# A change to a kernel

A Trainium2 kernel in raw Bass. Each change is traced through the code before it is run; then its result is given, and at the end why.

## The inputs

From the reference program:

~~~python
kernel_name = 'mk_gnn_preln_d1_gnn_r64_ae5e61'
~~~

The reference program's inputs, by name, type and shape:

~~~text
x: float32 [50000, 256]
src: int32 [75000]
dst: int32 [75000]
L0_gnn_Wq: float32 [256, 256]
L0_gnn_Wk: float32 [256, 256]
L0_gnn_Wv: float32 [256, 256]
L0_gnn_Wo_w: float32 [256, 256]
L0_gnn_Wo_b: float32 [256]
L0_gnn_ln1_g: float32 [256]
L0_gnn_ln1_b: float32 [256]
L0_gnn_ln2_g: float32 [256]
L0_gnn_ln2_b: float32 [256]
L0_gnn_ffn_w1: float32 [256, 512]
L0_gnn_ffn_b1: float32 [512]
L0_gnn_ffn_w2: float32 [512, 256]
L0_gnn_ffn_b2: float32 [256]
~~~

## The kernel

This version passes the check below. Parts that the changes do not touch are left out, as marked.

~~~python
from contextlib import ExitStack
import concourse.bass as bass
from concourse import mybir
P = 128
FEAT = 256
HEADS = 8
HEAD = FEAT // HEADS
HID = 512
KH = FEAT // P
HM = HID // P
GT = 4
SGT = 8
SGN = SGT * P
QS = FEAT + HEADS
# ... lines 15 to 29 left out
def program(nc, x, src, dst, Wq, Wk, Wv, Wo, Wo_b, g1, b1, g2, b2, W1, fb1, W2, fb2, out):
    N = x.shape[0]
    E = src.shape[0]
    SG = -(-N // SGN)
    T = SG * SGT
    T0 = T - SGT
    LAP = SG * SGN - N
    NB = -(-T // P)
    NT = NB * P
    W = E // P + 4
    assert T + SGT <= NT and N < 65535 and N >= SGN and T0 * P < 32768 * 4
    qs_d = nc.dram_tensor("qs_table", [N, QS], fp32).ap()
    kv_d = nc.dram_tensor("kv_table", [N, 2 * FEAT], fp32).ap()
# ... lines 43 to 46 left out
    with outer:
        keep = lambda n, s, d=fp32: outer.enter_context(nc.sbuf_tensor(n, s, d))
        ident = keep("ident", [P, P])
        colf = keep("colf", [P, P])
        idx_src = keep("idx_src", [P, NT], u32)
        idx_dst = keep("idx_dst", [P, NT], u32)
        slot_dst = keep("slot_dst", [P, NT])
        tile_row = keep("tile_row", [P, NT])
        sself = keep("sself", [P, T, HEADS])
        rstd_all = keep("rstd_all", [P, T])
        nbias_all = keep("nbias_all", [P, T])
# ... lines 58 to 64 stand in the diff
        b1col = keep("b1col", [P, KH])
        with ExitStack() as early:
            wqkv = [early.enter_context(nc.sbuf_tensor(f"wqkv{k}", [P, KH, 3 * FEAT], fp32r)) for k in range(2)]
# ... lines 68 to 71 left out
def tensors(nc, stack):
    return (lambda n, s, d=fp32: stack.enter_context(nc.sbuf_tensor(n, s, d)),
            lambda n, s, d=fp32: stack.enter_context(nc.psum_tensor(n, s, d)),
            lambda n: stack.enter_context(nc.semaphore(n)))
def prepare(nc, env):
    (x, src, dst, ident, colf, idx_src, idx_dst, slot_dst, flag, vec, hb1, b1col, ep_src, ep_dst) = (
        env[k] for k in "x src dst ident colf idx_src idx_dst slot_dst flag vec hb1 b1col ep_src ep_dst".split())
    N, E, T, T0, LAP, NB, NT, W = (env[k] for k in "N E T T0 LAP NB NT W".split())
    PADS = (W + 1) * P - E
# ... lines 81 to 87 stand in the diff
        padd = sb("padd", [1, PADS], i32)
        pads = sb("pads", [1, PADS], i32)
        coli = sb("coli", [P, P], i32)
# ... lines 91 to 93 left out
        rowf = env["tile_row"]
# ... lines 95 to 106 left out
        first = sb("first", [P, 1])
# ... lines 108 to 121 left out
        vb = sb("vb", [P, NB, WIN])
        mi = sb("mi", [P, NB, WIN], i32)
        vi = sb("vi", [P, NB, WIN], i32)
# ... lines 125 to 130 stand in the diff
        vecs = sem("vectors_loaded")
        consts = sem("constants_made")
        wiped = sem("windows_wiped")
        padded = sem("edges_padded")
        edges = sem("edges_loaded")
        own = sem("dve_own")
        cmp_ready = sem("compare_ready")
        coarse_ready = sem("coarse_ready")
# ... lines 139 to 157 left out
            sp.dma_start(dn[:, :], ep_dst[1:W * P + 1].rearrange("(p c) -> p c", p=P)).then_inc(edges, 16)
            sp.dma_start(se[:, :], ep_src[0:W * P].rearrange("(p c) -> p c", p=P)).then_inc(edges, 16)
        @block.scalar
# ... lines 161 to 171 stand in the diff
            nc.gpsimd.memset(pads[:, :], PAD_SRC).then_inc(consts, 1)
            nc.gpsimd.memset(ident[:, :], 0.0)
            nc.gpsimd.memset(ones[:, :], 1.0)
# ... lines 175 to 179 left out
            nc.gpsimd.affine_select(out=ident[:, :], in_=ident[:, :], compare_op=ALU.not_equal, fill=1.0,
# ... lines 181 to 202 left out
        def _(pe):
            pe.wait_ge(cmp_ready, 1)
            pe.wait_ge(consts, 2)
            for h in range(2):
                for k in range(NB):
# ... lines 208 to 213 stand in the diff
            pe.wait_ge(consts, 3)
            for q, buf in enumerate((va, vb)):
                for k in range(NB):
                    tr = nc.tensor.transpose(pt[q][:, k * P:(k + 1) * P], buf[:, k, 0:P], ident[:, :])
            tr.then_inc(slots_turned, 1)
        @block.vector
        def _(v):
            done = [0]
            def seq(ins):
                done[0] += 1
                ins.then_inc(own, 1)
                v.wait_ge(own, done[0])
            v.wait_ge(consts, 2)
            seq(nc.vector.tensor_copy(colf[:, :], coli[:, :]))
# ... lines 228 to 237 left out
            seq(nc.vector.tensor_copy(first[:, :], de[:, 0:1]))
            seq(nc.vector.tensor_scalar(cmpm[:, 0, :], rowf[:, :], first[:, 0:1], None, ALU.is_gt))
            seq(nc.vector.tensor_scalar(rowl[:, :], rowf[:, :], float(P), None, ALU.add))
            nc.vector.tensor_scalar(cmpm[:, 1, :], rowl[:, :], first[:, 0:1], None, ALU.is_gt).then_inc(cmp_ready, 1)
# ... lines 242 to 248 left out
            seq(nc.vector.tensor_scalar(coarse[:, :], pc[:, 0:2 * NB], -1.0, 0.0, ALU.add, ALU.max))
# ... lines 250 to 264 left out
            seq(nc.vector.tensor_tensor(cnt[:, 0:NB], start[:, 1, :], start[:, 0, :], ALU.subtract))
# ... lines 266 to 268 left out
            seq(nc.vector.tensor_scalar(tot[:, 0:1], pc[0:1, 64:65], float(P * W), None, ALU.is_equal))
            seq(nc.vector.tensor_scalar(tot[:, 1:2], pc[0:1, 65:66], float(N), None, ALU.is_equal))
            seq(nc.vector.tensor_scalar(tot[:, 2:3], pc[0:1, 66:67], 0.0, None, ALU.is_equal))
# ... lines 272 to 280 stand in the diff
            v.wait_ge(win_loaded, 16 * 6 * NB)
            seq(nc.vector.tensor_tensor(dl[:, :, :], wdst[:, :, :], bp[:, 0, :].unsqueeze(2).broadcast_to([P, NB, WIN]), ALU.subtract))
# ... lines 283 to 292 left out
            seq(nc.vector.tensor_tensor(vb[:, :, :], dl[:, :, :], off[:, :].unsqueeze(2).broadcast_to([P, NB, WIN]), ALU.add))
# ... lines 294 to 313 left out
            nc.vector.tensor_copy(idx_src[:, :], pt[0][:, 0:NT])
            seq(nc.vector.tensor_copy(slot_dst[:, :], pt[1][:, 0:NT]))
# ... lines 316 to 318 left out
def inverse_deviation(nc, v, own, base, stat, tmp, tmpi, rstd, nbias):
# ... lines 320 to 322 left out
    nc.vector.tensor_tensor(diff, mean_e, mean_o, ALU.subtract).then_inc(own, 1)
# ... lines 324 to 343 left out
def project(nc, env):
    x, qs_d, kv_d, ident, sself, rstd_all, nbias_all, wqkv = (
        env[k] for k in "x qs_d kv_d ident sself rstd_all nbias_all wqkv".split())
    N, SG = env["N"], env["SG"]
    with ExitStack() as stack:
        sb, ps, sem = tensors(nc, stack)
# ... lines 350 to 360 left out
        tp = [ps(f"tp{k}", [P, 512]) for k in range(KH)]
# ... lines 362 to 369 left out
        h_ready = sem("h_ready")
# ... lines 371 to 380 left out
        def rows(i, b):
            first = (N - SGN) if isinstance(i, int) and i == SG - 1 else i * SGN
            return bass.ds(first + b * GT * P, GT * P)
        def every(eng, body):
            body(0)
            with eng.Fori(1, SG - 1) as i:
                body(i)
            body(SG - 1)
        @block.sync
        def _(sp):
            def load(i, b):
                if not (isinstance(i, int) and i == 0):
                    sp.wait_ge(h_ready, 2 * i + b - 1)
                sp.dma_start(xg[b][:, :, :], x[rows(i, b), :].rearrange("(j p) c -> p j c", p=P)).then_inc(x_loaded[b], 16)
            def store(i, b):
                sp.wait_ge(score_ready, 2 * i + b + 1)
                sp.dma_start(qs_d[rows(i, b), :].rearrange("(j p) c -> p j c", p=P), qs[b][:, :, :]).then_inc(qs_stored[b], 16)
                sp.wait_ge(kv_ready, GT * (2 * i + b + 1))
                sp.dma_start(kv_d[rows(i, b), :].rearrange("(j p) c -> p j c", p=P), kv[b][:, :, :]).then_inc(kv_stored[b], 16)
# ... lines 400 to 424 left out
        def _(v):
            def norm(i, b, t):
# ... lines 427 to 432 left out
                if not (isinstance(i, int) and i == 0):
                    v.wait_ge(h_ready, g - 1)
# ... lines 435 to 437 left out
                nc.vector.tensor_copy(nbias_all[:, bass.ds(t, GT)], nbias[b][:, :]).then_inc(norm_ready, 1)
            def low(i, b):
                g = 2 * i + b
                for k in range(KH):
                    v.wait_ge(hi_ready, KH * g + k + 1)
                    nc.vector.tensor_tensor(ht[b][1][:, k, :], tp[k][:, :], ht[b][0][:, k, :].bitcast(fp32),
                                            ALU.subtract).then_inc(lo_ready, 1)
# ... lines 445 to 455 left out
            def body(i):
                final = isinstance(i, int) and i == SG - 1
                for b in range(2):
                    if not (final and b == 1):
                        low(*((i, 1) if b == 0 else (i + 1, 0)))
                    if not final:
                        norm(i + 1, b, SGT * (i + 1) + GT * b)
                    scores(i, b, SGT * i + GT * b)
# ... lines 464 to 468 left out
        def _(act):
            def make_h(i, b):
                g = 2 * i + b
                act.wait_ge(norm_ready, g + 1)
                if not (isinstance(i, int) and i == 0):
                    act.wait_ge(turned, KH * (g - 1))
# ... lines 475 to 477 left out
                ins.then_inc(h_ready, 1)
            def high(i, b):
# ... lines 480 to 482 left out
                for k in range(KH):
                    act.wait_ge(turned, KH * g + k + 1)
                    nc.scalar.activation(ht[b][0][:, k, :], tp[k][:, :], ACT.Copy).then_inc(hi_ready, 1)
            def stage(i, b):
# ... lines 487 to 490 left out
                for j in range(GT):
                    act.wait_ge(projected, GT * g + j + 1)
                    nc.scalar.activation(kv[b][:, j, :], kvp[j][:, :], ACT.Copy).then_inc(kv_ready, 1)
                    if j % 2:
                        nc.scalar.activation(qs[b][:, j - 1:j + 1, 0:FEAT], qp[j // 2][:, :, :], ACT.Copy).then_inc(q_ready, 1)
            def body(i):
                final = isinstance(i, int) and i == SG - 1
                for b in range(2):
                    if not (final and b == 1):
                        high(*((i, 1) if b == 0 else (i + 1, 0)))
                    if not final:
                        make_h(i + 1, b)
                    stage(i, b)
# ... lines 504 to 508 left out
        def _(pe):
            def turn(i, b):
                g = 2 * i + b
                pe.wait_ge(h_ready, g + 1)
                for k in range(KH):
                    if not (isinstance(i, int) and i == 0 and b == 0):
                        pe.wait_ge(lo_ready, KH * (g - 1) + k + 1)
# ... lines 516 to 518 left out
            def multiply(i, b):
                g = 2 * i + b
                pe.wait_ge(lo_ready, KH * (g + 1))
                for j in range(GT):
# ... lines 523 to 527 left out
                    for k in range(KH):
                        for a, w in ((0, 0), (0, 1), (1, 0)):
                            lhs = ht[b][a][:, k, j * P:(j + 1) * P]
                            nc.tensor.matmul(qp[j // 2][:, j % 2, :], lhs, wqkv[w][:, k, 0:FEAT], start=n == 0, stop=n == 5)
                            mm = nc.tensor.matmul(kvp[j][:, :], lhs, wqkv[w][:, k, FEAT:3 * FEAT], start=n == 0, stop=n == 5)
                            n += 1
                    mm.then_inc(projected, 1)
            def body(i):
                for b in range(2):
                    if isinstance(i, int) and i == 0 and b == 0:
                        turn(0, 0)
                    nxt = (i, 1) if b == 0 else (i + 1, 0)
                    if not (isinstance(i, int) and i == SG - 1 and b == 1):
                        turn(*nxt)
                    multiply(i, b)
            every(pe, body)
def general(nc, env):
    (ident, colf, tile_row, idx_src, idx_dst, slot_dst, sself, flag, qs_d, kv_d, ep_src, ep_dst, agg_d) = (
        env[k] for k in "ident colf tile_row idx_src idx_dst slot_dst sself flag qs_d kv_d ep_src ep_dst agg_d".split())
    N, E, T, T0, LAP = (env[k] for k in "N E T T0 LAP".split())
    C = -(-E // P)
    with ExitStack() as stack:
        sb, ps, sem = tensors(nc, stack)
# ... lines 551 to 597 left out
        def walk(eng, chunk, before=None, after=None):
# ... lines 599 to 608 left out
        def _(sp):
            need = sp.value_load(flag[0:1, 0:1], min_val=0, max_val=1)
            with sp.If(need > 0):
# ... lines 612 to 623 left out
                sp.dma_start(kv_d[:, FEAT:2 * FEAT], agg_d).then_inc(rewritten, 16)
# ... lines 625 to 660 left out
        def _(pe):
            need = pe.value_load(flag[0:1, 0:1], min_val=0, max_val=1)
            with pe.If(need > 0):
                def chunk(s, t, c, second):
# ... lines 665 to 670 left out
                    else:
                        pe.wait_ge(hot_ready, n + 1)
                        nc.tensor.transpose(otp[:, 0:P], ehot[:, :], ident[:, :]).then_inc(hot_turned, 1)
# ... lines 674 to 679 left out
        def _(v):
            need = v.value_load(flag[0:1, 0:1], min_val=0, max_val=1)
            with v.If(need > 0):
                def before(t):
                    v.wait_ge(tile_own, TILE_STEPS * t + 1)
                    nc.vector.tensor_copy(base[:, :], tile_row[:, bass.ds(t, 1)]).then_inc(tile_own, 1)
                def chunk(s, t, c, second):
# ... lines 687 to 690 left out
                    nc.vector.tensor_tensor(rel[:, :], ids[:, 1:2], base[:, :], ALU.subtract).then_inc(own, 1)
# ... lines 692 to 694 left out
                    if not second:
                        nc.vector.tensor_scalar(ehot[:, :], colf[:, :], rel[:, 0:1], None, ALU.is_equal).then_inc(own, 1)
# ... lines 697 to 699 left out
                        nc.vector.tensor_tensor(spread[:, :, :], ehot[:, :].unsqueeze(1).broadcast_to([P, HEADS, P]),
                                                pos[:, :].unsqueeze(2).broadcast_to([P, HEADS, P]), ALU.mult).then_inc(spread_ready, 1)
# ... lines 702 to 708 left out
                    else:
                        nc.vector.tensor_scalar(ehot[:, :], colf[:, :], rel[:, 0:1], None, ALU.is_equal).then_inc(hot_ready, 1)
# ... lines 711 to 714 left out
                        nc.vector.tensor_tensor(score[:, :], score[:, :], mep[:, 0:HEADS], ALU.subtract).then_inc(own, 1)
# ... lines 716 to 718 left out
                        nc.vector.tensor_tensor(wm[:, 0:FEAT].rearrange("p (h d) -> p h d", d=HEAD),
                                                ekv[:, FEAT:2 * FEAT].rearrange("p (h d) -> p h d", d=HEAD),
                                                wm[:, FEAT:QS].unsqueeze(2).broadcast_to([P, HEADS, HEAD]), ALU.mult).then_inc(wm_ready, 1)
# ... lines 722 to 725 left out
                def after(t, row):
# ... lines 727 to 732 left out
                    nc.vector.tensor_tensor(res[:, :].rearrange("p (h d) -> p h d", d=HEAD),
                                            acc[:, 0:FEAT].rearrange("p (h d) -> p h d", d=HEAD),
                                            inv[:, :].unsqueeze(2).broadcast_to([P, HEADS, HEAD]), ALU.mult).then_inc(res_ready, 1)
                    v.wait_ge(res_ready, t + 1)
                    nc.vector.memset(gmax[:, :], 0.0)
                    nc.vector.memset(acc[:, :], 0.0).then_inc(tile_own, 1)
                nc.vector.memset(gmax[:, :], 0.0)
# ... lines 740 to 748 stand in the diff
    with ExitStack() as stack:
        sb, ps, sem = tensors(nc, stack)
        isrc = sb("isrc", [P, SGT], u32)
        idst = sb("idst", [P, SGT], u32)
        qg = sb("qg", [P, SGT, QS])
        kvg = sb("kvg", [P, SGT, 2 * FEAT])
        qk = sb("qk", [P, SGT, FEAT])
        tin = sb("tin", [P, 4, SGT, HEADS])
# ... lines 757 to 767 left out
        pslot = sb("pslot", [P, SGT, HEADS])
        sel = sb("sel", [P, SGT, 2, HEADS])
        hot = sb("hot", [P, SGT, P])
        msg = sb("msg", [P, SGT, FEAT])
        alone = sb("alone", [P, 3, SGT, HEADS])
        pself = sb("pself", [P, SGT, HEADS])
# ... lines 774 to 777 left out
        hres = sb("hres", [P, GT, FEAT])
        agg = sb("agg", [P, GT, FEAT])
        at = [sb(f"at{k}", [P, KH, GT * P], fp32r) for k in range(2)]
        mid = sb("mid", [P, GT, FEAT])
# ... lines 782 to 788 stand in the diff
        tmpi = [sb(f"tmpi_of{k}", [P, GT], i32) for k in range(2)]
        rstd = [sb(f"rstd_of{k}", [P, GT]) for k in range(2)]
        nbias = [sb(f"nbias_of{k}", [P, GT]) for k in range(2)]
        tp = [ps(f"tq{k}", [P, 512]) for k in range(KH)]
        segp = [ps(f"segp{k}", [P, 2, FEAT]) for k in range(2)]
        yp = [ps(f"yp{k}", [P, 2, FEAT]) for k in range(2)]
        hp = ps("hp", [P, 512])
        ap = ps("ap", [P, 512])
        chunk_bank = [hp, tp[0], tp[1], hp]
# ... lines 798 to 812 left out
        msg_ready = sem("messages_ready")
# ... lines 814 to 816 left out
        h_ready = sem("h_again")
# ... lines 818 to 821 left out
        agg_ready = sem("agg_ready")
        agg_turned = sem("agg_turned")
        at_hi = sem("at_high")
        at_lo = sem("at_low")
# ... lines 826 to 840 stand in the diff
        fin_ready = sem("out_ready")
        block = stack.enter_context(nc.Block())
        ATT = 21
        def is_first(i, b=0):
            return isinstance(i, int) and i == 0 and b == 0
        def is_last(i):
            return isinstance(i, int) and i == SG - 1
        def before(i, b):
            return (i, 0, 2 * i) if b else (i - 1, 1, 2 * i - 1)
        def every(eng, body):
            body(0)
            with eng.Fori(1, SG - 1) as i:
                body(i)
            body(SG - 1)
        def rows(i, b):
            first = (N - SGN) if is_last(i) else i * SGN
            return bass.ds(first + b * GT * P, GT * P)
        @block.sync
        def _(sp):
            def load(i, b):
                g = 2 * i + b
                if not (isinstance(i, int) and i == 0):
                    sp.wait_ge(h_ready, g - 1)
                    sp.wait_ge(xb_ready, g - 1)
                sp.dma_start(xg[b][:, :, :], x[rows(i, b), :].rearrange("(j p) c -> p j c", p=P)).then_inc(x_loaded[b], 16)
                if not (isinstance(i, int) and i == 0):
                    sp.wait_ge(agg_ready, 2 * (g - 1))
                sp.dma_start(vrow[b][:, :, :], kv_d[rows(i, b), FEAT:2 * FEAT].rearrange("(j p) c -> p j c", p=P)).then_inc(v_loaded[b], 16)
            def store(i, b):
                sp.wait_ge(fin_ready, 2 * i + b + 1)
                sp.dma_start(out[rows(i, b), :].rearrange("(j p) c -> p j c", p=P), fin[b][:, :, :]).then_inc(stored[b], 16)
            for b in range(2):
# ... lines 873 to 887 stand in the diff
            store(SG - 2, 1)
            for b in range(2):
                sp.wait_ge(stored[b], 16 * SG)
            store(SG - 1, 0)
            store(SG - 1, 1)
            for b in range(2):
                sp.wait_ge(stored[b], 16 * (SG + 1))
# ... lines 895 to 902 stand in the diff
                        bounds_check=top_row, oob_is_err=False).then_inc(gathered, 16)
                    nc.gpsimd.indirect_dma_start(
                        out=kvg[:, t, :], out_offset=None, in_=kv_d,
                        in_offset=bass.IndirectOffsetOnAxis(ap=isrc[:, t:t + 1], axis=0),
                        bounds_check=top_row, oob_is_err=False).then_inc(gathered, 16)
            def weigh_own(i, b):
                pool.wait_ge(v_loaded[b], 16 * (i + 1))
                pool.wait_ge(pself_ready, i + 1)
# ... lines 911 to 961 stand in the diff
                g = 2 * i + b
                act.wait_ge(nrm_ready, g + 1)
                act.wait_ge(x_loaded[b], 16 * (i + 1))
                if not is_first(i, b):
                    act.wait_ge(mid_sum, 2 * g)
                for j in range(GT):
                    ins = nc.scalar.activation(hres[:, j, :], xg[b][:, j, :], ACT.Relu, bias=nrm[b][:, 1, j:j + 1],
                                               scale=nrm[b][:, 0, j:j + 1])
                ins.then_inc(h_ready, 1)
            def gelus(gp, first):
# ... lines 972 to 982 stand in the diff
                    act.wait_ge(agg_turned, KH * g + k + 1)
                    if not is_first(i, b) and k == 0:
                        act.wait_ge(wo_done, 2 * g)
                    nc.scalar.activation(at[0][:, k, :], tp[k][:, :], ACT.Copy).then_inc(at_hi, 1)
# ... lines 987 to 990 left out
            def norm1(i, b):
                act.wait_ge(n1_own, (LN_STEPS + 1) * (2 * i + b + 1))
                for j in range(GT):
                    ins = nc.scalar.activation(mid[:, j, :], mid[:, j, :], ACT.Identity, bias=nbias[0][:, j:j + 1], scale=rstd[0][:, j:j + 1])
                ins.then_inc(z1_ready, 1)
            def mid_high(i, b):
                g = 2 * i + b
                for k in range(KH):
# ... lines 999 to 1005 stand in the diff
                    ins = nc.scalar.activation(fin[bp][:, j, :], fin[bp][:, j, :], ACT.Identity, bias=nbias[1][:, j:j + 1], scale=rstd[1][:, j:j + 1])
                ins.then_inc(z2_ready, 1)
            exps(0)
            h_again(0, 0)
            def body(i):
                for b in range(2):
                    _, bp, gp = before(i, b)
                    if not is_first(i, b):
                        gelus(gp, is_first(i))
                    agg_high(i, b)
                    if b == 1 and not is_last(i):
                        exps(i + 1)
                    norm1(i, b)
                    mid_high(i, b)
                    if not is_first(i, b):
                        norm2(gp, bp)
                    if b == 0:
                        h_again(i, 1)
                    elif not is_last(i):
                        h_again(i + 1, 0)
            every(act, body)
# ... lines 1027 to 1029 left out
        def _(v):
            def stage_norm(i, b):
                g = 2 * i + b
                if not (isinstance(i, int) and i == 0):
                    v.wait_ge(h_ready, g - 1)
                nc.vector.tensor_copy(nrm[b][:, 0, :], rstd_all[:, bass.ds(SGT * i + GT * b, GT)])
                nc.vector.tensor_copy(nrm[b][:, 1, :], nbias_all[:, bass.ds(SGT * i + GT * b, GT)]).then_inc(nrm_ready, 1)
            def att_scores(i):
                v.wait_ge(gathered, 16 * 2 * SGT * (i + 1))
                if not is_first(i):
# ... lines 1040 to 1046 left out
            def att_max(i):
# ... lines 1048 to 1054 left out
                nc.vector.tensor_scalar(alone[:, 0, :, :], sself[:, bass.ds(SGT * i, SGT), :], 0.0, None, ALU.min).then_inc(att_own, 1)
# ... lines 1056 to 1062 left out
                nc.vector.tensor_tensor(less[:, 1, :], own_t[:, :], top[:, :], ALU.subtract).then_inc(less_ready, 1)
# ... lines 1064 to 1084 left out
            def att_messages(i):
# ... lines 1086 to 1093 left out
                for t in range(SGT):
                    nc.vector.tensor_scalar(hot[:, t, :], colf[:, :], tin[:, 2, t, 0:1], None, ALU.is_equal)
                nc.vector.tensor_copy(isrc[:, :], idx_src[:, bass.ds(SGT * i + SGT, SGT)])
                nc.vector.tensor_copy(idst[:, :], idx_dst[:, bass.ds(SGT * i + SGT, SGT)])
                v.wait_ge(att_own, c + 1)
                nc.vector.tensor_tensor(
                    msg[:, :, :].rearrange("p t (h d) -> p t h d", d=HEAD),
                    kvg[:, :, FEAT:2 * FEAT].rearrange("p t (h d) -> p t h d", d=HEAD),
                    pslot[:, :, :].unsqueeze(3).broadcast_to([P, SGT, HEADS, HEAD]), ALU.mult).then_inc(msg_ready, 1)
            def att_own_weights(i):
# ... lines 1104 to 1110 left out
                if not is_first(i):
                    v.wait_ge(vself_ready, 2 * i)
                nc.vector.tensor_tensor(pself[:, :, :], alone[:, 2, :, :], got[:, :, 0, :], ALU.add).then_inc(pself_ready, 1)
            def sum_agg(i, b):
                g = 2 * i + b
                v.wait_ge(vself_ready, g + 1)
                if not is_first(i, b):
                    v.wait_ge(agg_turned, KH * g)
                for k in range(2):
                    v.wait_ge(seg_done, 2 * g + k + 1)
                    nc.vector.tensor_tensor(agg[:, 2 * k:2 * k + 2, :], segp[k][:, :, :], vrow[b][:, 2 * k:2 * k + 2, :], ALU.add).then_inc(agg_ready, 1)
            def agg_low(i, b):
                g = 2 * i + b
                for k in range(KH):
                    v.wait_ge(at_hi, KH * g + k + 1)
                    nc.vector.tensor_tensor(at[1][:, k, :], tp[k][:, :], at[0][:, k, :].bitcast(fp32), ALU.subtract).then_inc(at_lo, 1)
            def sum_mid(i, b):
                g = 2 * i + b
# ... lines 1129 to 1138 stand in the diff
                ins.then_inc(n1_own, 1)
                v.wait_ge(n1_own, (LN_STEPS + 1) * g + 1)
                inverse_deviation(nc, v, n1_own, (LN_STEPS + 1) * g + 1, stat[0], tmp[0], tmpi[0], rstd[0][:, :], nbias[0][:, :])
# ... lines 1142 to 1155 stand in the diff
                for k in range(2):
                    v.wait_ge(ffn_done, 2 * gp + k + 1)
                    nc.vector.tensor_tensor(fin[bp][:, 2 * k:2 * k + 2, :], yp[k][:, :, :], res2[bp][:, 2 * k:2 * k + 2, :], ALU.add).then_inc(fin_sum, 1)
            def finish_group(ip, bp, gp):
                v.wait_ge(fin_sum, 2 * gp + 2)
# ... lines 1161 to 1163 left out
                c = (LN_STEPS + 2) * gp
                v.wait_ge(n2_own, c + 1)
                inverse_deviation(nc, v, n2_own, c + 1, stat[1], tmp[1], tmpi[1], rstd[1][:, :], nbias[1][:, :])
                v.wait_ge(z2_ready, gp + 1)
                nc.vector.tensor_tensor(fin[bp][:, :, :], fin[bp][:, :, :], vec[:, G2, :].unsqueeze(1).broadcast_to([P, GT, FEAT]),
                                        ALU.mult).then_inc(n2_own, 1)
                v.wait_ge(n2_own, c + LN_STEPS + 2)
                v.wait_ge(xb_ready, gp + 1)
                nc.vector.tensor_tensor(fin[bp][:, :, :], fin[bp][:, :, :], xb[bp][:, :, :], ALU.add).then_inc(fin_ready, 1)
# ... lines 1173 to 1175 left out
            nc.vector.tensor_copy(isrc[:, :], idx_src[:, 0:SGT])
            nc.vector.tensor_copy(idst[:, :], idx_dst[:, 0:SGT])
# ... lines 1178 to 1185 left out
            def body(i):
                for b in range(2):
                    ip, bp, gp = before(i, b)
                    if b == 0:
                        stage_norm(i, 1)
                    elif not is_last(i):
                        stage_norm(i + 1, 0)
                    attend = b == 1 and not is_last(i)
                    sum_agg(i, b)
                    agg_low(i, b)
                    if attend:
                        att_max(i + 1)
                    sum_mid(i, b)
                    if attend:
                        att_weights(i + 1)
                    scale_mid(i, b)
                    if attend:
                        att_messages(i + 1)
                    if not is_first(i, b):
                        sum_fin(ip, bp, gp)
                    mid_low(i, b)
                    if not is_first(i, b):
                        finish_group(ip, bp, gp)
                    if b == 0 and not is_last(i):
                        att_scores(i + 1)
                    if attend:
                        att_own_weights(i + 1)
            every(v, body)
# ... lines 1214 to 1216 left out
        def _(pe):
            def product(out_ap, pairs):
                n = 0
                for lhs, rhs in pairs:
                    for a, c in ((0, 0), (0, 1), (1, 0)):
                        mm = nc.tensor.matmul(out_ap, lhs[a], rhs[c], start=n == 0, stop=n == 3 * len(pairs) - 1)
                        n += 1
                return mm
            def turn_scores(i):
                pe.wait_ge(tin_ready, i + 1)
                if not is_first(i):
                    pe.wait_ge(pself_ready, i)
                for k in range(3):
                    tr = nc.tensor.transpose(ap[:, k * P:(k + 1) * P], tin[:, k:k + 2, :, :].rearrange("p k t h -> p (k t h)"), ident[:, :])
                tr.then_inc(tin_turned, 1)
            def turn_weights(i):
                pe.wait_ge(tback_ready, i + 1)
                for k in range(3):
                    tr = nc.tensor.transpose(ap[:, k * SH:k * SH + P], tback[:, k, :], ident[:, :])
                tr.then_inc(tback_turned, 1)
            def select_loops(i):
                pe.wait_ge(msg_ready, i + 1)
                for t in range(SGT):
                    mm = nc.tensor.matmul(ap[:, 256 + 16 * t:272 + 16 * t], hot[:, t, :],
                                          sel[:, t, :, :].rearrange("p s h -> p (s h)"), start=True, stop=True)
                mm.then_inc(sel_turned, 1)
            def segments(i, b):
                g = 2 * i + b
# ... lines 1245 to 1251 stand in the diff
            def turn_agg(i, b):
                g = 2 * i + b
                pe.wait_ge(agg_ready, 2 * g + 2)
                if not is_first(i, b):
                    pe.wait_ge(gelu_done, HM * g - 1)
                for k in range(KH):
                    for j in range(GT):
                        tr = nc.tensor.transpose(tp[k][:, j * P:(j + 1) * P], agg[:, j, k * P:(k + 1) * P], ident[:, :])
                    tr.then_inc(agg_turned, 1)
            def project_out(i, b):
# ... lines 1262 to 1276 stand in the diff
                        tr = nc.tensor.transpose(tp[k][:, j * P:(j + 1) * P], mid[:, j, k * P:(k + 1) * P], ident[:, :])
                    tr.then_inc(mid_turned, 1)
            def hidden(gp, first):
                pe.wait_ge(ot_lo, KH * (gp + 1))
                for m in range(HM):
                    if m == 3:
                        pe.wait_ge(gelu_done, HM * gp + 1)
                    elif m == 0 and not first:
                        pe.wait_ge(gelu_done, HM * gp)
# ... lines 1286 to 1299 stand in the diff
            def body(i):
                for b in range(2):
                    ip, bp, gp = before(i, b)
                    attend = b == 1 and not is_last(i)
# ... lines 1304 to 1326 stand in the diff
    import numpy as np
    import concourse.bacc as bacc
# ... lines 1329 to 1340 left out
~~~

## The check

Each version is built for the chip and then run in the instruction-level simulator with its race detector on. The run must end, and the outputs must be finite and agree with the reference within bounds. A version can fail by a data race, a semaphore race, a deadlock, NaN or inf, wrong values, a read of memory that it has not written, or a refusal by the build. The simulator fills memory that was never written with NaN and refuses most reads of bytes that still belong to an earlier tile.

## Change 1, to the kernel above

~~~diff
--- before.py
+++ after.py
@@ -58,7 +58,7 @@
         flag = keep("flag", [1, 1], i32)
         wo = [keep(f"wo{k}", [P, KH, FEAT], fp32r) for k in range(2)]
         w1 = [keep(f"w1{k}", [P, KH, HID], fp32r) for k in range(2)]
-        w2 = [keep(f"w2{k}", [P, HM, FEAT], fp32r) for k in range(2)]
+        w2 = keep("w2", [P, HM, FEAT])
         vec = keep("vec", [P, 6, FEAT])
         WOB, G1, B1, G2, B2, FB2 = range(6)
         hb1 = keep("hb1", [P, HM])
@@ -81,7 +81,7 @@
     SPLIT = next(d for d in range(16, 0, -1) if E % d == 0)
     weights = [(env["Wq"], env["wqkv"], 0, FEAT), (env["Wk"], env["wqkv"], FEAT, FEAT),
                (env["Wv"], env["wqkv"], 2 * FEAT, FEAT), (env["Wo"], env["wo"], 0, FEAT),
-               (env["W1"], env["w1"], 0, HID), (env["W2"], env["w2"], 0, FEAT)]
+               (env["W1"], env["w1"], 0, HID)]
     with ExitStack() as stack:
         sb, ps, sem = tensors(nc, stack)
         raw = [sb(f"raw{i}", [P, w.shape[0] // P, w.shape[1]]) for i, (w, _, _, _) in enumerate(weights)]
@@ -125,6 +125,8 @@
         vo = sb("vo", [P, NB, WIN], i32)
         hole = sb("hole", [P, NB, WIN], i32)
         tot = sb("tot", [1, 4])
+        g1col = sb("g1col", [P, KH])
+        bias_ready = sem("hidden_bias_ready")
         pc = ps("pc", [P, 512])
         pt = [ps("pt0", [P, 512]), ps("pt1", [P, 512])]
         loaded = sem("weights_loaded")
@@ -161,11 +163,13 @@
         def _(act):
             for i, (w, _, _, _) in enumerate(weights):
                 act.dma_start(raw[i][:, :, :], w.rearrange("(k p) n -> p k n", p=P)).then_inc(loaded, 16)
+            act.dma_start(env["w2"][:, :, :], env["W2"].rearrange("(k p) n -> p k n", p=P)).then_inc(loaded, 16)
             for i, v in enumerate([env["Wo_b"], env["g1"], env["b1"], env["g2"], env["b2"], env["fb2"]]):
                 act.dma_start(vec[:, i, :], v.partition_broadcast(P)).then_inc(vecs, 16)
             act.dma_start(hb1[:, :], env["fb1"].rearrange("(m p) -> p m", p=P), allow_slow_non_contiguous=True).then_inc(vecs, 16)
             act.dma_start(b1col[:, :], env["b1"].rearrange("(m p) -> p m", p=P), allow_slow_non_contiguous=True).then_inc(vecs, 16)
-            act.wait_ge(vecs, 16 * 8)
+            act.dma_start(g1col[:, :], env["g1"].rearrange("(m p) -> p m", p=P), allow_slow_non_contiguous=True).then_inc(vecs, 16)
+            act.wait_ge(vecs, 16 * 9)
         @block.gpsimd
         def _(pool):
             nc.gpsimd.memset(padd[:, :], PAD_DST)
@@ -208,6 +212,13 @@
                     c = h * NB + k
                     mm = nc.tensor.matmul(pc[:, c:c + 1], cmpm[:, h, k * P:(k + 1) * P], ones[:, 0:1], start=True, stop=True)
             mm.then_inc(coarse_ready, 1)
+            pe.wait_ge(loaded, 16 * (len(weights) + 1))
+            pe.wait_ge(vecs, 16 * 9)
+            for m in range(HM):
+                for k in range(KH):
+                    mm = nc.tensor.matmul(pc[:, 96 + m:97 + m], raw[4][:, k, m * P:(m + 1) * P], b1col[:, k:k + 1],
+                                          start=k == 0, stop=k == KH - 1)
+            mm.then_inc(bias_ready, 1)
             pe.wait_ge(sums_ready, 1)
             nc.tensor.matmul(pc[:, 64:67], ones[:, :], sums[:, :], start=True, stop=True).then_inc(tot_ready, 1)
             pe.wait_ge(slots_ready, 1)
@@ -272,9 +283,13 @@
             seq(nc.vector.tensor_tensor(tot[:, 0:1], tot[:, 0:1], tot[:, 1:2], ALU.mult))
             seq(nc.vector.tensor_tensor(tot[:, 0:1], tot[:, 0:1], tot[:, 2:3], ALU.mult))
             seq(nc.vector.tensor_scalar(flag[:, :], tot[:, 0:1], -1.0, 1.0, ALU.mult, ALU.add))
-            v.wait_ge(vecs, 16 * 8)
+            v.wait_ge(vecs, 16 * 9)
             seq(nc.vector.tensor_tensor(vec[:, 5, :], vec[:, 5, :], vec[:, 2, :], ALU.add))
-            v.wait_ge(loaded, 16 * len(weights))
+            v.wait_ge(loaded, 16 * (len(weights) + 1))
+            v.wait_ge(bias_ready, 1)
+            seq(nc.vector.tensor_tensor(hb1[:, :], hb1[:, :], pc[:, 96:96 + HM], ALU.add))
+            for k in range(KH):
+                seq(nc.vector.tensor_scalar(raw[4][:, k, :], raw[4][:, k, :], g1col[:, k:k + 1], None, ALU.mult))
             for i, (_, parts, c, n) in enumerate(weights):
                 seq(nc.vector.tensor_copy(parts[0][:, :, c:c + n], raw[i][:, :, :]))
                 seq(nc.vector.tensor_tensor(parts[1][:, :, c:c + n], raw[i][:, :, :], parts[0][:, :, c:c + n].bitcast(fp32), ALU.subtract))
@@ -740,9 +755,9 @@
                 nc.vector.memset(acc[:, :], 0.0).then_inc(tile_own, 1)
                 walk(v, chunk, before, after)
 def finish(nc, env):
-    (x, out, qs_d, kv_d, ident, colf, idx_src, idx_dst, slot_dst, sself, rstd_all, nbias_all, wo, w1, w2, vec, hb1, b1col) = (
+    (x, out, qs_d, kv_d, ident, colf, idx_src, idx_dst, slot_dst, sself, rstd_all, nbias_all, wo, w1, w2, vec, hb1) = (
         env[k] for k in ("x out qs_d kv_d ident colf idx_src idx_dst slot_dst sself rstd_all nbias_all "
-                         "wo w1 w2 vec hb1 b1col").split())
+                         "wo w1 w2 vec hb1").split())
     N, SG = env["N"], env["SG"]
     WOB, G1, B1, G2, B2, FB2 = range(6)
     SH = SGT * HEADS
@@ -782,7 +797,6 @@
         ot = [sb(f"ot{k}", [P, KH, GT * P], fp32r) for k in range(2)]
         res2 = [sb(f"res2{b}", [P, GT, FEAT]) for b in range(2)]
         hid = sb("hid", [P, HM, GT * P])
-        hd = [sb(f"hd{k}", [P, HM, GT * P], fp32r) for k in range(2)]
         fin = [sb(f"fin{b}", [P, GT, FEAT]) for b in range(2)]
         stat = [sb(f"stat_of{k}", [P, GT, 6]) for k in range(2)]
         tmp = [sb(f"tmp_of{k}", [P, 5, GT]) for k in range(2)]
@@ -826,15 +840,13 @@
         wo_done = sem("projected_out")
         mid_sum = sem("residual_summed")
         z1_ready = sem("normed1")
-        mid_ready = sem("mid_ready")
+        mid_scaled = sem("mid_scaled")
         mid_turned = sem("mid_turned")
         ot_hi = sem("ot_high")
         ot_lo = sem("ot_low")
         res2_ready = sem("residual2_ready")
         chunk_done = sem("hidden_chunk")
         gelu_done = sem("gelu_done")
-        hd_hi = sem("hidden_high")
-        hd_lo = sem("hidden_low")
         ffn_done = sem("ffn_done")
         fin_sum = sem("residual2_summed")
         z2_ready = sem("normed2")
@@ -873,15 +885,11 @@
                 sp.sem_inc(stored[b], 16)
             load(0, 0)
             load(0, 1)
-            load(1, 0)
-            store(0, 0)
-            with sp.Fori(1, SG - 2) as i:
-                load(i, 1)
-                store(i - 1, 1)
+            with sp.Fori(0, SG - 2) as i:
                 load(i + 1, 0)
                 store(i, 0)
-            load(SG - 2, 1)
-            store(SG - 3, 1)
+                load(i + 1, 1)
+                store(i, 1)
             load(SG - 1, 0)
             store(SG - 2, 0)
             load(SG - 1, 1)
@@ -895,8 +903,8 @@
         @block.gpsimd
         def _(pool):
             top_row = pool.to_reg(N - 1)
-            def gather(i):
-                for t in range(SGT):
+            def gather(i, half):
+                for t in range(GT * half, GT * half + GT):
                     nc.gpsimd.indirect_dma_start(
                         out=qg[:, t, :], out_offset=None, in_=qs_d,
                         in_offset=bass.IndirectOffsetOnAxis(ap=idst[:, t:t + 1], axis=0),
@@ -911,51 +919,48 @@
                 vh = vrow[b][:, :, :].rearrange("p j (h d) -> p (j h) d", d=HEAD)
                 ph = pself[:, GT * b:GT * b + GT, :].rearrange("p j h -> p (j h)").unsqueeze(2).broadcast_to([P, GT * HEADS, HEAD])
                 nc.gpsimd.tensor_tensor(vh, vh, ph, ALU.mult).then_inc(vself_ready, 1)
-            def residuals(i, b):
-                g = 2 * i + b
-                pool.wait_ge(h_ready, g + 1)
+            def first_residual(i, b):
+                pool.wait_ge(h_ready, 2 * i + b + 1)
                 nc.gpsimd.tensor_tensor(hres[:, :, :], hres[:, :, :], vec[:, WOB, :].unsqueeze(1).broadcast_to([P, GT, FEAT]),
                                         ALU.add).then_inc(hres_ready, 1)
+            def last_residual(i, b):
                 pool.wait_ge(x_loaded[b], 16 * (i + 1))
                 if not (isinstance(i, int) and i == 0):
-                    pool.wait_ge(fin_ready, g - 1)
+                    pool.wait_ge(fin_ready, 2 * i + b - 1)
                 nc.gpsimd.tensor_tensor(xb[b][:, :, :], xg[b][:, :, :], vec[:, B2, :].unsqueeze(1).broadcast_to([P, GT, FEAT]),
                                         ALU.add).then_inc(xb_ready, 1)
-            def hidden_low(gp):
-                for m in range(HM):
-                    pool.wait_ge(hd_hi, HM * gp + m + 1)
-                    nc.gpsimd.tensor_tensor(hd[1][:, m, :], hid[:, m, :], hd[0][:, m, :].bitcast(fp32), ALU.subtract).then_inc(hd_lo, 1)
             def second_residual(i, b):
-                g = 2 * i + b
-                pool.wait_ge(mid_ready, g + 1)
-                if not (isinstance(i, int) and i == 0):
-                    pool.wait_ge(fin_sum, 2 * (g - 1))
-                nc.gpsimd.tensor_tensor(res2[b][:, :, :], mid[:, :, :], vec[:, FB2, :].unsqueeze(1).broadcast_to([P, GT, FEAT]),
+                pool.wait_ge(mid_scaled, 2 * i + b + 1)
+                nc.gpsimd.tensor_tensor(res2[b][:, :, :], res2[b][:, :, :], vec[:, FB2, :].unsqueeze(1).broadcast_to([P, GT, FEAT]),
                                         ALU.add).then_inc(res2_ready, 1)
             nc.gpsimd.memset(qg[:, :, :], 0.0)
             nc.gpsimd.memset(kvg[:, :, :], 0.0).then_inc(cleared, 1)
             pool.wait_ge(cleared, 2)
-            gather(0)
+            gather(0, 0)
+            gather(0, 1)
+            pool.wait_ge(msg_ready, 1)
             weigh_own(0, 0)
+            gather(1, 0)
             def body(i):
-                for b in range(2):
-                    if b == 0 and not is_last(i):
-                        pool.wait_ge(msg_ready, i + 1)
-                        residuals(i, b)
-                        gather(i + 1)
-                        if not is_first(i, b):
-                            hidden_low(before(i, b)[2])
-                    else:
-                        if not is_first(i, b):
-                            hidden_low(before(i, b)[2])
-                        residuals(i, b)
-                    second_residual(i, b)
-                    if b == 0:
-                        weigh_own(i, 1)
-                    elif not is_last(i):
-                        weigh_own(i + 1, 0)
-            every(pool, body)
-            hidden_low(2 * SG - 1)
+                first_residual(i, 0)
+                if not is_last(i):
+                    gather(i + 1, 1)
+                last_residual(i, 0)
+                second_residual(i, 0)
+                weigh_own(i, 1)
+                first_residual(i, 1)
+                last_residual(i, 1)
+                second_residual(i, 1)
+                if not is_last(i):
+                    pool.wait_ge(msg_ready, i + 2)
+                    weigh_own(i + 1, 0)
+            body(0)
+            gather(2, 0)
+            with pool.Fori(1, SG - 2) as i:
+                body(i)
+                gather(i + 2, 0)
+            body(SG - 2)
+            body(SG - 1)
         @block.scalar
         def _(act):
             def h_again(i, b):
@@ -972,11 +977,8 @@
                 for m in range(HM):
                     act.wait_ge(chunk_done, HM * gp + m + 1)
                     if not first and m == 0:
-                        act.wait_ge(hd_lo, HM * gp)
                         act.wait_ge(ffn_done, 2 * gp)
                     nc.scalar.activation(hid[:, m, :], chunk_bank[m][:, :], ACT.Gelu, bias=hb1[:, m:m + 1]).then_inc(gelu_done, 1)
-                    act.wait_ge(gelu_done, HM * gp + m + 1)
-                    nc.scalar.activation(hd[0][:, m, :], hid[:, m, :], ACT.Copy).then_inc(hd_hi, 1)
             def agg_high(i, b):
                 g = 2 * i + b
                 for k in range(KH):
@@ -999,7 +1001,7 @@
                     act.wait_ge(mid_turned, KH * g + k + 1)
                     if not is_first(i, b) and k == 0:
                         act.wait_ge(chunk_done, HM * g)
-                    nc.scalar.activation(ot[0][:, k, :], tp[k][:, :], ACT.Identity, bias=b1col[:, k:k + 1]).then_inc(ot_hi, 1)
+                    nc.scalar.activation(ot[0][:, k, :], tp[k][:, :], ACT.Copy).then_inc(ot_hi, 1)
             def norm2(gp, bp):
                 act.wait_ge(n2_own, (LN_STEPS + 2) * gp + LN_STEPS + 1)
                 for j in range(GT):
@@ -1129,10 +1131,10 @@
                 v.wait_ge(hres_ready, g + 1)
                 if not is_first(i, b):
                     v.wait_ge(mid_turned, KH * g)
-                    v.wait_ge(res2_ready, g)
+                    v.wait_ge(mid_scaled, g)
                 for k in range(2):
                     v.wait_ge(wo_done, 2 * g + k + 1)
-                    nc.vector.tensor_tensor(mid[:, 2 * k:2 * k + 2, :], yp[k][:, :, :], hres[:, 2 * k:2 * k + 2, :], ALU.add).then_inc(mid_sum, 1)
+                    nc.vector.tensor_tensor(mid[:, 2 * k:2 * k + 2, :], segp[k][:, :, :], hres[:, 2 * k:2 * k + 2, :], ALU.add).then_inc(mid_sum, 1)
                 v.wait_ge(mid_sum, 2 * g + 2)
                 for j in range(GT):
                     ins = nc.vector.bn_stats(stat[0][:, j, :], mid[:, j, :])
@@ -1142,14 +1144,15 @@
             def scale_mid(i, b):
                 g = 2 * i + b
                 v.wait_ge(z1_ready, g + 1)
-                nc.vector.tensor_tensor(mid[:, :, :], mid[:, :, :], vec[:, G1, :].unsqueeze(1).broadcast_to([P, GT, FEAT]),
-                                        ALU.mult).then_inc(mid_ready, 1)
+                if not (isinstance(i, int) and i == 0):
+                    v.wait_ge(fin_sum, 2 * (g - 1))
+                nc.vector.tensor_tensor(res2[b][:, :, :], mid[:, :, :], vec[:, G1, :].unsqueeze(1).broadcast_to([P, GT, FEAT]),
+                                        ALU.mult).then_inc(mid_scaled, 1)
             def mid_low(i, b):
                 g = 2 * i + b
                 for k in range(KH):
                     v.wait_ge(ot_hi, KH * g + k + 1)
-                    nc.vector.scalar_tensor_tensor(ot[1][:, k, :], tp[k][:, :], b1col[:, k:k + 1], ot[0][:, k, :].bitcast(fp32),
-                                                   ALU.add, ALU.subtract).then_inc(ot_lo, 1)
+                    nc.vector.tensor_tensor(ot[1][:, k, :], tp[k][:, :], ot[0][:, k, :].bitcast(fp32), ALU.subtract).then_inc(ot_lo, 1)
             def sum_fin(ip, bp, gp):
                 v.wait_ge(res2_ready, gp + 1)
                 v.wait_ge(stored[bp], 16 * (ip + 1))
@@ -1245,7 +1248,7 @@
                 pe.wait_ge(msg_ready, i + 1)
                 for j in range(GT):
                     if j % 2 == 0 and not is_first(i, b):
-                        pe.wait_ge(agg_ready, 2 * (g - 1) + j // 2 + 1)
+                        pe.wait_ge(mid_sum, 2 * (g - 1) + j // 2 + 1)
                     mm = nc.tensor.matmul(segp[j // 2][:, j % 2, :], hot[:, GT * b + j, :], msg[:, GT * b + j, :], start=True, stop=True)
                     if j % 2:
                         mm.then_inc(seg_done, 1)
@@ -1262,15 +1265,13 @@
                 g = 2 * i + b
                 pe.wait_ge(at_lo, KH * (g + 1))
                 for j in range(GT):
-                    if j % 2 == 0 and not (is_first(i, b) or (is_first(i) and b == 1)):
-                        pe.wait_ge(fin_sum, 2 * (g - 2) + j // 2 + 1)
-                    mm = product(yp[j // 2][:, j % 2, :],
+                    mm = product(segp[j // 2][:, j % 2, :],
                                  [([at[a][:, k, j * P:(j + 1) * P] for a in range(2)], [wo[a][:, k, :] for a in range(2)]) for k in range(KH)])
                     if j % 2:
                         mm.then_inc(wo_done, 1)
             def turn_mid(i, b):
                 g = 2 * i + b
-                pe.wait_ge(mid_ready, g + 1)
+                pe.wait_ge(z1_ready, g + 1)
                 for k in range(KH):
                     pe.wait_ge(at_lo, KH * g + k + 1)
                     for j in range(GT):
@@ -1286,14 +1287,17 @@
                     product(chunk_bank[m][:, :],
                             [([w1[a][:, k, m * P:(m + 1) * P] for a in range(2)], [ot[a][:, k, :] for a in range(2)])
                              for k in range(KH)]).then_inc(chunk_done, 1)
-            def feed(gp, k2, g_mid):
-                if k2 == 0:
-                    pe.wait_ge(hd_lo, HM * (gp + 1))
-                pe.wait_ge(mid_sum, 2 * g_mid + k2 + 1)
-                for j in (2 * k2, 2 * k2 + 1):
-                    mm = product(yp[k2][:, j % 2, :],
-                                 [([hd[a][:, m, j * P:(j + 1) * P] for a in range(2)], [w2[a][:, m, :] for a in range(2)]) for m in range(HM)])
-                mm.then_inc(ffn_done, 1)
+            def feed(gp, tiles, first=False):
+                for j in tiles:
+                    if j == 0:
+                        pe.wait_ge(gelu_done, HM * (gp + 1))
+                    if j % 2 == 0 and not first:
+                        pe.wait_ge(fin_sum, 2 * (gp - 1) + j // 2 + 1)
+                    for m in range(HM):
+                        mm = nc.tensor.matmul(yp[j // 2][:, j % 2, :], hid[:, m, j * P:(j + 1) * P], w2[:, m, :],
+                                              start=m == 0, stop=m == HM - 1)
+                    if j % 2:
+                        mm.then_inc(ffn_done, 1)
             turn_scores(0)
             turn_weights(0)
             select_loops(0)
@@ -1304,23 +1308,24 @@
                     segments(i, b)
                     if not is_first(i, b):
                         hidden(gp, is_first(i))
+                    if attend:
+                        turn_scores(i + 1)
                     turn_agg(i, b)
+                    if not is_first(i, b):
+                        feed(gp, (0,), is_first(i))
                     project_out(i, b)
                     if not is_first(i, b):
-                        feed(gp, 0, gp + 1)
+                        feed(gp, (1, 2), is_first(i))
                     if attend:
                         turn_weights(i + 1)
                     if not is_first(i, b):
-                        feed(gp, 1, gp + 1)
+                        feed(gp, (3,))
                     turn_mid(i, b)
-                    if b == 0 and not is_last(i):
-                        turn_scores(i + 1)
                     if attend:
                         select_loops(i + 1)
             every(pe, body)
             hidden(2 * SG - 1, False)
-            feed(2 * SG - 1, 0, 2 * SG - 1)
-            feed(2 * SG - 1, 1, 2 * SG - 1)
+            feed(2 * SG - 1, range(GT))
 _INS = ["x", "src", "dst", "L0_gnn_Wq", "L0_gnn_Wk", "L0_gnn_Wv", "L0_gnn_Wo_w", "L0_gnn_Wo_b", "L0_gnn_ln1_g",
         "L0_gnn_ln1_b", "L0_gnn_ln2_g", "L0_gnn_ln2_b", "L0_gnn_ffn_w1", "L0_gnn_ffn_b1", "L0_gnn_ffn_w2", "L0_gnn_ffn_b2"]
 def kernel(**inputs):
~~~

### Trace

1. Hunks in order.
- `w2` becomes one fp32 `[P, HM, FEAT]`. W2 leaves `weights`, so `raw` has 5 entries.
- New `g1col` and `bias_ready`.
- ACT loads W2 straight into `w2` and g1 into `g1col`; `vecs` goes to 16*9.
- PE adds b1·W1 matmuls into `pc[:, 96:100]`.
- DVE adds them to `hb1` and scales `raw[4]` by g1.
- `hd`, `hd_hi`, `hd_lo` go; `mid_ready` becomes `mid_scaled`.
- SP loop is re-rolled. Pool has half gathers and split residuals.
- Gelu keeps only `hid`. `ot` loses its bias.
- `sum_mid` and `project_out` move from `yp` to `segp`. `scale_mid` writes `res2[b]`.
- `feed` goes tile by tile on fp32. `turn_scores` moves to b == 1.

2. Algebra: is the fold right? z is the normed `mid`. Before, FFN input was z*g1+b1. Now W1 rows are scaled by g1, and `hb1` gains W1ᵀb1 from the unscaled `raw[4]`. `weights[4]` is W1, and `g1col[p,k]` = g1[128k+p] matches row layout `(k p)`. The residual is z*g1+FB2, and `vec[:, 5]` already gains `vec[:, 2]` = b1. Values agree.

3. New names: who writes them first? `w2` is written by an ACT DMA counted in `loaded`, and DVE waits 16*6 (5 raw plus w2). `g1col` and `b1col` are covered by `vecs` 144 = 6+3 DMAs. `raw[4]` is scaled only after `bias_ready`, so PE has finished reading it. Each DVE step runs through `seq`.

4. SP: does the re-rolled order differ? Old: load(1,0), store(0,0), load(1,1), store(0,1), load(2,0), and so on. New loop from i=0: load(1,0), store(0,0), load(1,1), store(0,1). At i=SG-3 it ends with load(SG-2,1), store(SG-3,1), which is the old tail. The order is the same.

5. Pool gathers: can half gathers overwrite live data? gather(1,0) follows `msg_ready` 1, when the kvg reads of supergroup 0 are done and isrc/idst hold supergroup 1. Body(i) ends with `pool.wait_ge(msg_ready, i + 2)`, then gather(i+2,0); its second half is in body(i+1). att_messages(i+1) rewrites isrc only after att_scores(i+1) saw `gathered` at 256*(i+2), both halves. Last: Fori ends at i=SG-3 with gather(SG-1,0), and body(SG-2) does half 1. Counts close with no mixing, because gather(i+1,0) is issued only after att_scores(i) passed its wait.

6. Pool cycle? Body(i) needs `mid_scaled` 2i+1 from scale_mid(i,0), which needs `fin_sum` 4i-2. The final `msg_ready` i+2 comes from DVE body (i,1), which needs first_residual(i,1) and weigh_own(i,1), both earlier on Pool. last_residual(i,1) needs `fin_ready` 2i, finished in DVE body (i,0). No cycle.

7. `turn_scores(i+1)` in PE body (i,1) waits `tin_ready` i+2, incremented at the end of DVE body (i,0). That needs gather(i+1,1), which follows first_residual(i,0), and finish_group(2i-1), whose feed ended in PE body (i,0). `pself_ready` i+1 still guards the `ap` columns. It precedes turn_agg(i,1), which DVE needs only in body (i,1). No stall.

8. `segp` now serves twice. turn_agg waits `agg_ready` 2g+2, so both banks have been read before project_out(g). segments(g) waits `mid_sum` 2(g-1)+1, then +2. Middle g=5: 9 and 10, the two sums of group 4. `wo_done` rises per bank after its odd tile, so DVE reads a bank PE has left. This closes.

9. `feed`: tile 0 waits `gelu_done` 4(gp+1) and `fin_sum` 2(gp-1)+1; tile 2 waits +2. For gp=0 `first` skips this. Gelu of gp waits `ffn_done` 2gp before rewriting `hid`. Tile 1's `start` clears bits of a bank where tile 0 is complete; data stays, as the Trainium skill's PSUM page states. `hid` and `w2` are both fp32, so operands pair.

10. `res2[b]`: DVE writes after `fin_sum` 2(g-1), so sum_fin(g-2) has read it. Pool adds after `mid_scaled`, and sum_fin waits `res2_ready`. `sum_mid` waits `mid_scaled` g and `mid_turned` 2g before rewriting `mid`. turn_mid and scale_mid both only read `mid`, after `z1_ready`. Closed.

11. The new bias matmuls: who else uses bank `pc`? `pc` is `[P, 512]` fp32, exactly one 2 KiB bank. PE does `mm.then_inc(coarse_ready, 1)`, then waits only `loaded` 96 and `vecs` 144, and writes `pc[:, 96 + m:97 + m]`. DVE, once the coarse counts exist, reads `pc[:, 0:2 * NB]` into `coarse`. Does anything on the PE side follow that read? Both awaited semaphores are raised by ACT DMAs, which do not follow the DVE. The next PE wait that follows DVE, `sums_ready`, comes after the bias matmuls; it guarded the former next write `pc[:, 64:67]`.

12. Could bytes excuse it? Columns 0:2NB and 96:100 are disjoint. The Trainium skill's PSUM page says a TensorE write and a VectorE read of one bank and quadrant collide even at disjoint columns. All four quadrants are involved on both sides. With weights landed before the edge tables are compared, PE goes straight from the count matmuls to the bias matmuls while DVE reads. With weights late, the read ends first; no printed line forces that.

13. The other `pc` reads: `tot` follows `tot_ready`, issued after the bias matmuls; the `hb1` addition follows `bias_ready`, and PE has no later `pc` write. Only the coarse read is exposed.

14. Weighing: the main pipeline's waits close, including the riskiest reuse, `segp`, through `agg_ready` and `mid_sum`. The one open place is the unordered PE write beside the DVE read of bank `pc`. It depends on whether the detector works by bank, so a clean pass stays quite possible. The expected first failure is a PSUM bank conflict in `prepare`.

Verdict before the run: it fails with a data race (chance of passing: 48 in 100).

### Result

The version failed with a data race.

~~~text
PsumBankConflict: PSUM bank conflict (core 0): DVE READ(pc) and the earlier PE WRITE(pc) both use PSUM bank 0, partitions 0-31, and nothing orders them: the earlier instruction is PE instruction #16 and engine DVE is only synchronized with PE instructions through #8.
Prior Instruction I-222 :  PE Matmult out=[dt.float32@pc_set+99:[[512, 128], [1, 1]]] in=[dt.float32@b1col_set+1:[[2, 128], [1, 1]], dt.float32@raw4_set+896:[[1024, 128], [1, 128]]] start_tensor_calc=False stop_tensor_calc=True tile_size=(128, 128) tile_position=(0, 0)  update:S[hidden_bias_ready]++1
Current Instruction I-279 : DVE TensorScalarPtr wait:S[coarse_ready]>=1 out=[dt.float32@coarse_set:[[8, 128], [1, 8]]] in=[dt.float32@pc_set:[[512, 128], [1, 8]], -1, 0] op0=AluOpType.add reverse0=False op1=AluOpType.max reverse1=False apply_transpose=False is_tensor_scalar_addr=False is_scalar_tensor_tensor=False is_tensor_tensor_scan=False negate_second_output=False  update:S[dve_own]++1
~~~

## Trying a fix

Step 11 found this fault. The earlier access, PE's `bias_ready` matmul at `pc_set+99`, is PE instruction #16; DVE's `coarse` read follows PE only through #8. `sums_ready`, which already guarded the next write of `pc`, must therefore precede the bias matmuls.

~~~diff
--- before.py
+++ after.py
@@ -213,4 +213,5 @@
                     mm = nc.tensor.matmul(pc[:, c:c + 1], cmpm[:, h, k * P:(k + 1) * P], ones[:, 0:1], start=True, stop=True)
             mm.then_inc(coarse_ready, 1)
+            pe.wait_ge(sums_ready, 1)
             pe.wait_ge(loaded, 16 * (len(weights) + 1))
             pe.wait_ge(vecs, 16 * 9)
@@ -220,5 +221,4 @@
                                           start=k == 0, stop=k == KH - 1)
             mm.then_inc(bias_ready, 1)
-            pe.wait_ge(sums_ready, 1)
             nc.tensor.matmul(pc[:, 64:67], ones[:, :], sums[:, :], start=True, stop=True).then_inc(tot_ready, 1)
             pe.wait_ge(slots_ready, 1)
~~~

The bias matmuls now sit between `sums_ready` and the `pc[:, 64:67]` matmul, so the coarse read is over before them and the `tot` reads come after them. DVE awaits `bias_ready` only after using `tot`, so no cycle appears. No count changes. The remaining risk is a second fault in the rebuilt pipeline of `finish`, which the stop in `prepare` may have hidden. Chance of passing: 77 in 100.

The patched version passed the check.

The run confirms that `pe.wait_ge(sums_ready, 1)` ahead of the bias matmuls closes the fault; the patched version was not run on a chip. It is a cure: PE's write now follows DVE's read. That `sums_ready` comes after the read rests on left-out lines. "must therefore precede" is too strong: a PSUM tensor of its own, in another bank, would also do. Given up is the bias matmuls' overlap with DVE's work up to `sums_ready`.

## Why change 1 failed

The Trainium skill's PSUM page gives the rule: a TensorE write against a VectorE read of one bank and quadrant raises an error even at disjoint columns, and colliding readers mostly get wrong data. So on a chip the coarse counts could be read wrong if the two overlap in time (not run). Before the change PE's next wait after the counts was `sums_ready`, ahead of its next write to that bank.

The trace in hindsight. The forecast of the failure was right. Steps 11 and 12 decided it. Step 14's doubt, "whether the detector works by bank", is settled: it does. Step 5 rests on left-out lines for where `att_scores` reads its gathers, steps 6 and 7 for the waits and increments in the left-out parts of DVE's functions, step 11 for where DVE raises `sums_ready`, and step 13 for DVE's wait on `tot_ready`. The patched version leaves the main pipeline as the change made it and passes, which fits steps 4 to 10 closing there, as far as the simulator shows.

To carry over. When a change adds a TensorE write to spare columns of a PSUM tensor, check that waits order it, before or after, against every read or write of that bank and quadrant by VectorE or ScalarE, because disjoint columns do not separate the two.
